# A change to a kernel

A Trainium2 kernel in raw Bass. Each change is traced through the code before it is run; then its result is given, and at the end why.

## The inputs

From the reference program:

~~~python
kernel_name = 'mk_gnn_resnorm_d4_gnn_r64_0a89d3'
~~~

The reference program's inputs, by name, type and shape:

~~~text
x: float32 [100000, 48]
src: int32 [25000]
dst: int32 [25000]
edge_attr_40: float32 [25000, 40]
edge_attr_48: float32 [25000, 48]
edge_weight: float32 [25000]
node_type_119: int32 [100000]
node_vec: float32 [100000]
L0_gnn_eps: float32 [1]
L1_gnn_W: float32 [48, 48]
L1_gnn_b: float32 [48]
L2_gnn_W: float32 [48, 48]
L2_gnn_b: float32 [48]
L3_gnn_W1: float32 [48, 40]
L3_gnn_b1: float32 [48]
L3_gnn_W2: float32 [48, 48]
L3_gnn_b2: float32 [48]
L3_gnn_emb: float32 [119, 32]
L3_gnn_adaptW: float32 [32, 32]
L3_gnn_gamma: float32 [48]
L3_gnn_beta: float32 [48]
~~~

## The kernel

This version passes the check below. Parts that the changes do not touch are left out, as marked.

~~~python
from contextlib import ExitStack, contextmanager
import concourse.bass as bass
from concourse import mybir
P = 128
D = 48
N = 100000
CN = 784
NP = P * CN
E = 25000
CE = 196
EP = P * CE
R = 28
H = 14
NBLK = CE // R
DBLK = CN // R
PER = DBLK // NBLK
XW = 52
YW = D + 1
RW = 99
DIS, PLACE = D + 49, D + 50
A_DIM = 40
EW = 91
Z = 120
# ... lines 24 to 30 stand in the diff
MESSAGES = {2 * (c - 1) if c < 13 else GROUPS: c for c in range(2, 14)}
AT_START = {0: 2, 1: 3, 2: 4, 3: 5, 4: 6, 5: 7, 8: 11}
AT_END = {5: 8, 6: 9, 7: 10, 8: 12, 9: 13}
SKIP = float(1 << 20)
# ... lines 35 to 40 left out
class Count:
    def __init__(self, sem, step=1):
        self.sem, self.step, self.n, self.turn = sem, step, 0, 0
    def add(self):
        self.n += self.step
        return self.step
    def up(self, times=1):
        self.n += self.step * times
        return self.now()
    def now(self):
        return self.turn + self.n
def sort_turns():
    now, turns = 0, []
# ... lines 54 to 59 left out
        now = (now + min(m, 8)) % 2
# ... lines 61 to 64 left out
        before = {c: c.n for c in per}
# ... lines 66 to 73 left out
def bass_gnn(nc, A, OUT):
    ALU, ACT, X = mybir.AluOpType, mybir.ActivationFunctionType, mybir.AxisListType.X
    ctx = ExitStack()
    with ctx:
        def sb(name, shape, dt=F32):
            return ctx.enter_context(nc.sbuf_tensor(name, shape, dt))
        def sem(name):
            return ctx.enter_context(nc.semaphore(name))
# ... lines 82 to 103 left out
        GX = sb("GX", [P, CE, RW - D])
# ... lines 105 to 109 left out
        sq = sb("sq", [P, 2, R, D])
# ... lines 111 to 113 left out
        hT = sb("hT", [98, 2, 512])
        w1c = sb("w1c", [98, 96])
        mu = sb("mu", [P, 2, R])
        var = sb("var", [P, 2, R])
        std = sb("std", [P, 2, R])
# ... lines 119 to 133 left out
        nv = sb("nv", [P, CE])
# ... lines 135 to 138 left out
        ident = sb("ident", [P, P])
# ... lines 140 to 148 left out
        zcol = sb("zcol", [P, 1])
        ztb = sb("ztb", [CE // 2, 2, P], BF16)
        logit = sb("logit", [Z, Z])
        rows = sb("rows", [P, 3, D])
# ... lines 153 to 159 stand in the diff
        zero1 = sb("zero1", [P, 1])
        flag = sb("flag", [1, 2], I32)
        stage = sumb[:, :, 0:H * D].rearrange("p h (c d) -> p h c d", d=D)
        stage1 = sumb[:, :, 0:H * YW].rearrange("p h (c d) -> p h c d", d=YW)
        sums = sumb[:, :, :].rearrange("p h (d c) -> p h d c", d=D)
        su = sub[:, :, :].rearrange("p h w -> p (h w)")[:, 0:R * D].rearrange("p (c d) -> p c d", d=D)
        terms = sub[:, :, :].rearrange("p h (d c) -> p h d c", d=D)
        gflat = GX[:, :, :].rearrange("p c w -> p (c w)")
        iota = gflat[:, 0:CN // 2].bitcast(I16)
        ohc = gflat[:, 400:400 + 2 * CN].bitcast(BF16).rearrange("p (h c) -> p h c", h=4)
        ohp = gflat[:, 3000:3000 + 4 * P].bitcast(BF16).rearrange("p (a h c) -> p a h c", a=2, h=4)
        away = gflat[:, 3600:3600 + 4 * P].bitcast(BF16).rearrange("p (a h c) -> p a h c", a=2, h=4)
        lane = gflat[:, 4200:4200 + P]
        minus = gflat[:, 2000:2000 + CE]
        colf = gflat[:, 2300:2300 + CE]
        parf = gflat[:, 2500:2500 + CE]
# ... lines 176 to 181 stand in the diff
        pos = gflat[:, 7000:7000 + SORT_C].bitcast(I32)
        aez = gflat[0:G, 6800:6800 + Z]
        dflat = din[:, :, :].rearrange("p h w -> p (h w)")
        eaG = dflat[0:A_DIM, 0:H * P]
# ... lines 186 to 191 left out
        masked = sq[:, :, :, :].rearrange("p h c d -> p (h c d)")[:, 1600:1600 + 8 * Z].rearrange("p (c z) -> p c z", z=Z)
# ... lines 193 to 197 left out
        cum = gflat[:, 7300:7300 + CN]
        none = gflat[:, 8100:8100 + CN]
        deg = gflat[:, 8900:8900 + CN]
        ring4 = ring[:, :, :, :].rearrange("p h c w -> p (h c w)")[:, 0:4 * H * D].rearrange(
            "p (h c d) -> p h c d", h=4, d=D)
        back = gflat[:, 0:2 * H * RW].rearrange("p (h c w) -> p h c w", h=2, w=RW)
        put4 = zs[:, :].bitcast(I32)
        PS = ctx.enter_context(nc.psum_tensor("PS", [P, 8 * 512], F32))
        psT0, psT1, psA, psB, psC, psO0, psG, psS = (PS[:, k * 512:(k + 1) * 512] for k in range(8))
        psT = [psT0, psT1]
        psO = [psO0, psA, psB, psC, psS]
# ... lines 209 to 219 stand in the diff
            "dve", "act", "pool",
            "look", "flag", "g_ld", "g_ask", "g_turned", "g_dve", "g_pool", "g_sorted", "g_places", "g_fill",
            "g_rows", "g_trans", "g_copied", "g_ea", "g_st", "g_free",
            "consts", "edges", "ea48", "init", "spread", "returned", "pool_turns", "pe_turns",
            "hot", "lane_ready", "lane_hot", "counted", "deg_done", "col_ready", "xa_ld0", "xa_ld1", "xa_done",
            "ld0", "ld1", "in_free", "out_ready", "st0", "st1", "short_done",
            "centered", "squared", "var_ready", "std_ready",
            "fill0", "fill1", "ring_free", "scanned", "xs_free", "sc0", "sc1",
            "rows_ready", "rows_new", "idx_ready",
            "h_ready", "trans", "hT_ready", "mm", "mm_used", "ask_act", "act_done", "ask_pe", "pe_done",
            "mlp_ld0", "mlp_ld1", "mlp_ld2", "mlp_ld3", "mlp_free", "hots", "mlp_t", "mlp_a", "mlp_o", "mlp_g",
# ... lines 231 to 237 stand in the diff
                    "srt_st", "srt_ld", "rb_st0", "rb_st1", "rb_ld0", "rb_ld1", "h2_st", "srt_in", "zt_st", "z_ld0", "z_ld1",
                    "h2_fill0", "h2_fill1", "h2_fill2", "h2_fill3") + ROWS
        def views(*names):
            return [Count(S[n], 16 if n in FROM_DMA else 1) for n in names]
        block = ctx.enter_context(nc.Block())
        @block.sync
        def _(sp):
            consts, edges, ea48, look = views("consts", "edges", "ea48", "look")
            for to, of in ((dstI[:, :], A["dst"][1:EP + 1]), (t0[:, :].bitcast(I32), A["dst"][2:EP + 2])):
                sp.dma_start(to, of.rearrange("(p c) -> p c", p=P)).then_inc(look.sem, look.add())
            for to, name in ((ident[:], "ident"), (iota, "iota"), (iotaz[:], "iotaz"), (identb[:], "identb"),
                             (w1b[:], "w1b"), (w2b[:], "w2b"), (embT, "embT"), (adT, "adT"), (psgn[:], "psgn"), (pos, "pos")):
                sp.dma_start(to, A[name]).then_inc(consts.sem, consts.add())
            sp.wait_ge(S["w1c"], 3)
            for a in range(2):
                f, d = slice(a * A_DIM, (a + 1) * A_DIM), slice(a * D, (a + 1) * D)
                sp.dma_start(wm1[f, d], A["wm1"]).then_inc(consts.sem, consts.add())
                sp.dma_start(bm1[d, :], A["bm1"]).then_inc(consts.sem, consts.add())
                sp.dma_start(wm2[d, d], A["wm2"][0:D, :]).then_inc(consts.sem, consts.add())
                sp.dma_start(wm2[2 * D:2 * D + 1, d], A["wm2"][D:D + 1, :]).then_inc(consts.sem, consts.add())
            for at, of in ((0, 0), (D + 1, D)):
                sp.dma_start(w1c[at:at + D, :], A["w1b"][of:of + D, :]).then_inc(consts.sem, consts.add())
            sp.dma_start(w1c[2 * D + 1:2 * D + 2, :], A["w1b"][2 * D:2 * D + 1, :]).then_inc(consts.sem, consts.add())
            for j, name in enumerate(("b2", "gamma", "beta")):
                sp.dma_start(rows[:, j, :], A[name].broadcast_to([P, D])).then_inc(consts.sem, consts.add())
            sp.dma_start(c2e[:, :], A["eps"].broadcast_to([P, 1])).then_inc(consts.sem, consts.add())
            def sort_edges():
# ... lines 265 to 272 left out
                with loop(sp, CE // H, {g_rows: 1, g_ea: 1, g_st: 5}) as c:
                    cols = bass.ds(c * H, H)
                    sp.wait_ge(g_rows.sem, g_rows.up())
                    for of, table in ((A_DIM + D, SRC_D[1:EP + 1]), (A_DIM + D + 1, DST_D[1:EP + 1])):
                        sp.dma_start(table.rearrange("(p c) -> p c", p=P)[:, cols], ring[:, 0, :, of].bitcast(I32),
                                     allow_slow_non_contiguous=True).then_inc(g_st.sem, g_st.add())
                    sp.dma_start(EW_D.rearrange("(p c) -> p c", p=P)[:, cols], ring[:, 0, :, A_DIM + D + 2],
                                 allow_slow_non_contiguous=True).then_inc(g_st.sem, g_st.add())
# ... lines 281 to 287 left out
                for table, name in ((SRC_D, "src"), (DST_D, "dst")):
                    for at in (0, EP + 1):
                        sp.dma_start(table[at:at + 1], A[name][at:at + 1]).then_inc(g_st.sem, g_st.add())
                sp.wait_ge(g_st.sem, g_st.now())
            def load_edges(src, dst, weight, ea):
                n, m = edges.n, ea48.n
                for to, of in ((srcI[:, :], src[1:EP + 1]), (dstI[:, :], dst[1:EP + 1]),
                               (t0[:, :].bitcast(I32), dst[2:EP + 2]), (cnt[:, :].bitcast(I32), dst[0:EP]),
                               (ew, weight)):
                    sp.dma_start(to, of.rearrange("(p c) -> p c", p=P)).then_inc(edges.sem, edges.add())
# ... lines 298 to 302 left out
            unsorted = sp.value_load(flag[0:1, 0:1], min_val=0, max_val=1)
            with sp.If(unsorted != 0):
                sort_edges()
                load_edges(SRC_D, DST_D, EW_D, EA48_D)
# ... lines 307 to 312 stand in the diff
            def xa_load(h, k):
                sp.dma_start(din[:, h, :], blk(A["xaux"], k, XW).rearrange("p c d -> p (c d)")
                    ).then_inc(xld[h].sem, xld[h].add())
            def xa_store(h, k):
                sp.wait_ge(col_ready.sem, col_ready.up())
                sp.dma_start(blk(XA, k, XW).rearrange("p c d -> p (c d)"), din[:, h, :]
                    ).then_inc(st[h].sem, st[h].add())
            xa_load(0, 0)
            xa_load(1, 1)
            for i in range(DBLK // 2 - 1):
                for h in range(2):
                    xa_store(h, 2 * i + h)
                for h in range(2):
                    sp.wait_ge(st[h].sem, st[h].now())
# ... lines 327 to 329 left out
            for h in range(2):
                sp.wait_ge(st[h].sem, st[h].now())
            sp.sem_inc(S["xa_done"], 1)
            in_free, out_ready = views("in_free", "out_ready")
            def load(h, k, table, w):
                sp.wait_ge(in_free.sem, in_free.up())
                sp.dma_start(din[:, h, 0:R * w], blk(table, k, w).rearrange("p c d -> p (c d)")
                    ).then_inc(ld[h].sem, ld[h].add())
            def store(h, k, tables):
                sp.wait_ge(out_ready.sem, out_ready.up())
                for buf, table in tables:
                    sp.dma_start(blk(table, k, buf.shape[3]), buf[:, h, :, :]).then_inc(st[h].sem, st[h].add())
            def dense(table, w, tables, before=None):
# ... lines 343 to 353 left out
                for h in range(2):
                    sp.wait_ge(st[h].sem, st[h].now())
# ... lines 356 to 368 left out
            sp.wait_ge(S["zt_st"], 16 * 2)
            def edge_features(of):
                counts = mld + z_ld + [mfree, z_free]
                before = [m.n for m in counts]
                for k in range(GROUPS):
                    sp.wait_ge(z_free.sem, z_free.up())
# ... lines 375 to 400 left out
        def _(pool):
            fill, sc = views("fill0", "fill1"), views("sc0", "sc1")
# ... lines 403 to 407 left out
            def gather_turn(table, w, of, c, **skip):
                h = c % 2
                pool.wait_ge(ring_free.sem, ring_free.up())
                for t in range(H):
                    pool.indirect_dma_start(
                        ring[:, h, t, 0:w], None, table,
                        bass.IndirectOffsetOnAxis(ap=of[:, c * H + t:c * H + t + 1], axis=0), **skip
                            ).then_inc(fill[h].sem, fill[h].add())
            rows, xs_free = views(*ROWS), views("xs_free")[0]
# ... lines 417 to 502 left out
        def _(act):
            own, = views("act")
            fill = views("fill0", "fill1")
            spread, returned = views("spread", "returned")
            centered, var_ready, rows_new, scanned = views("centered", "var_ready", "rows_new", "scanned")
# ... lines 508 to 512 left out
            trans, ask = views("trans", "ask_act")
# ... lines 514 to 529 left out
            def squares(units):
                for h, u in units:
                    act.wait_ge(centered.sem, centered.up())
                    nc.scalar.activation(sq[:, h, :, :], u, ACT.Square).then_inc(S["squared"], 1)
            def roots(units, scale=1.0 / D):
                for h, u in units:
                    act.wait_ge(var_ready.sem, var_ready.up())
                    nc.scalar.activation(std[:, h, :], var[:, h, :], ACT.Sqrt, bias=lneps[:, 0:1],
                                         scale=scale).then_inc(S["std_ready"], 1)
            def norm(units, scale=1.0 / D):
                squares(units)
                roots(units, scale)
            def evacuate(groups=range(4), tall=96):
                for g in groups:
                    w = 256 if g == 3 else 512
                    act.wait_ge(trans.sem, trans.up())
                    nc.scalar.activation(hT[0:tall, g % 2, 0:w], psT[g % 2][0:tall, 0:w], ACT.Copy
                                         ).then_inc(S["hT_ready"], 1)
# ... lines 548 to 557 left out
            pair = [(0, du[:, 0, :, :]), (1, du[:, 1, :, :])]
            xld = views("xa_ld0", "xa_ld1")
            def degrees(k):
                for h in range(2):
                    act.wait_ge(xld[h].sem, xld[h].up())
                    rows_of, cols = din[:, h, :].rearrange("p (c w) -> p c w", w=XW), bass.ds((k + h) * R, R)
                    nc.scalar.activation(rows_of[:, :, D + 2], cum[:, cols], ACT.Copy).then_inc(own.sem, own.add())
                    nc.scalar.activation(rows_of[:, :, D + 3], deg[:, cols], ACT.Copy).then_inc(own.sem, own.add())
# ... lines 566 to 583 left out
            act.wait_ge(S["zt_ready"], 1)
            for a in range(2):
                act.dma_start(ZT[a * (CE // 2):(a + 1) * (CE // 2), :], ztb[:, a, :]).then_inc(S["zt_st"], 16)
# ... lines 587 to 655 left out
            for c in range(CE // H):
                h, cols = c % 2, slice(c * H, (c + 1) * H)
# ... lines 658 to 664 left out
                act.dma_start(recv[:, cols, :], ring[:, h, :, :]).then_inc(rec_st[h].sem, rec_st[h].add())
            to_stage(XS, 6, (1,))
            fill[0].n = fill[1].n = CE // 2 * 16
            rb_ld, h2_ready = views("rb_ld0", "rb_ld1"), views("h2_ready")[0]
# ... lines 669 to 684 stand in the diff
                act.dma_start(by_src[:, cols, :], ring[:, h, :, :]).then_inc(rb_st[h].sem, rb_st[h].add())
                nc.scalar.activation(nv[:, cols], ring[:, h, :, 2 * D], ACT.Copy).then_inc(own.sem, own.add())
                nc.scalar.activation(put4[:, cols], ring[:, h, :, PLACE], ACT.Copy).then_inc(own.sem, own.add())
                act.wait_ge(own.sem, own.now())
# ... lines 689 to 703 stand in the diff
                                     ).then_inc(own.sem, own.add())
                act.wait_ge(own.sem, own.now())
            def load_back(c, h):
                act.dma_start(back[:, h, :, :], by_src[:, bass.ds(c * H, H), :]).then_inc(rb_ld[h].sem, rb_ld[h].add())
            h2_rows = H2.rearrange("(p c) d -> p c d", p=P)
            for h in range(2):
                act.wait_ge(rb_st[h].sem, rb_st[h].now())
# ... lines 711 to 714 left out
            for i in range(NBLK):
                evacuate()
                cols = bass.ds(i * R, R)
                act.wait_ge(h2_ready.sem, h2_ready.up())
                act.dma_start(h2_rows[:, cols, :], M[:, cols, :]).then_inc(h2_st.sem, h2_st.add())
            for i in range(NBLK):
                norm(pair[:1])
                if i in SRC_PAIRS:
                    dense_pair()
            act.wait_ge(h2_st.sem, h2_st.now())
            ring_read.n = 2 * CE // H
            def terms_of(c, h, last=False):
                act.wait_ge(ring_read.sem, ring_read.up())
                if c + 4 < CE // H:
                    refill(c % 4)
                    act.sem_inc(S["h2_free"], 1)
                act.wait_ge(centered.sem, centered.up())
                nc.scalar.activation(sq[:, h, 0:H, :], du[:, h, 0:H, :], ACT.Square).then_inc(S["squared"], 1)
                before(c, h)
                act.wait_ge(var_ready.sem, var_ready.up())
                nc.scalar.activation(std[:, h, 0:H], var[:, h, 0:H], ACT.Sqrt, bias=lneps[:, 0:1],
                                     scale=1.0 / D).then_inc(S["std_ready"], 1)
# ... lines 737 to 753 stand in the diff
                    nc.scalar.activation(sq[:, 0, 0:H, :], halfP, ACT.Square).then_inc(S["squared"], 1)
                    act.wait_ge(var_ready.sem, var_ready.up())
                    nc.scalar.activation(std[:, 0, 0:H], var[:, 0, 0:H], ACT.Sqrt, bias=lneps[:, 0:1], scale=1.0 / D
                                         ).then_inc(S["std_ready"], 1)
# ... lines 758 to 762 left out
        def _(pe):
            T = nc.tensor
            hot, ask, h_ready, hT_ready, mm_used = views("hot", "ask_pe", "h_ready", "hT_ready", "mm_used")
            ld = views("ld0", "ld1")
            pe.wait_ge(S["consts"], 16 * 25)
            pe.wait_ge(S["init"], 1)
            def flip():
                pe.wait_ge(ask.sem, ask.up())
                T.transpose(psG[0:D + 1, 0:P], tail[:, :], ident[:, :]).then_inc(S["pe_done"], 1)
            def flip_back(at):
                pe.wait_ge(ask.sem, ask.up())
                T.transpose(psG[:, P:P + D + 1], shT[:, at:at + P], ident[0:D + 1, 0:D + 1]).then_inc(S["pe_done"], 1)
            def product(blocks, weights, w=D):
                tall = D + w
                def turn(k):
                    rows_of, h = blocks[k // 4]
                    g = k % 4
                    if g == 0 and h is not None:
                        pe.wait_ge(ld[h].sem, ld[h].up())
                    for j in range(2 if g == 3 else 4):
                        at = 2 * (4 * g + j) * w
                        last = T.transpose(psT[g % 2][0:tall, j * P:(j + 1) * P], rows_of[:, at:at + tall], ident[:, :])
                    last.then_inc(S["trans"], 1)
                turn(0)
                turn(1)
                for k in range(4 * len(blocks)):
                    g = k % 4
                    pe.wait_ge(hT_ready.sem, hT_ready.up())
                    used = mm_used.up()
                    if k < 2:
                        pe.wait_ge(mm_used.sem, used)
                    elif k >= 5:
                        pe.wait_ge(mm_used.sem, used - 3)
                    for j in range(2 if g == 3 else 4):
                        last = T.matmul(psO[k % 5][:, j * 96:(j + 1) * 96], hT[0:tall + 1, g % 2, j * P:(j + 1) * P],
                                        weights[:, :], start=True, stop=True)
                    last.then_inc(S["mm"], 1)
                    if k + 2 < 4 * len(blocks):
                        turn(k + 2)
            def sort_edges():
                g_ask, g_rows, g_copied = views("g_ask", "g_rows", "g_copied")
                for n in sort_turns()[0]:
                    pe.wait_ge(g_ask.sem, g_ask.up())
                    for h in range(2):
                        last = T.transpose(psT[0][:, h * P:(h + 1) * P], (vb, va)[n][:, h * P:(h + 1) * P], ident[:, :])
                    last.then_inc(S["g_turned"], 1)
# ... lines 809 to 821 left out
            T.matmul(psG[0:G, 0:Z], adT, embT, start=True, stop=True).then_inc(S["pe_done"], 1)
            pe.wait_ge(ask.sem, ask.up())
            T.matmul(psG[0:Z, 0:Z], embT, aez, start=True, stop=True).then_inc(S["pe_done"], 1)
# ... lines 825 to 828 left out
            def count_edges(g, start, stop):
# ... lines 830 to 832 left out
                for c in range(2):
                    last = T.matmul((psA, psB)[c][:, 0:CN // 2], ohp[:, lane_hot.n % 2, g, :],
                                    ohc[:, g, c * (CN // 2):(c + 1) * (CN // 2)],
                                    start=start, stop=stop, skip_group_check=True)
                last.then_inc(S["counted"], 1)
# ... lines 838 to 846 left out
            for n in sort_turns()[0]:
                pe.wait_ge(ask.sem, ask.up())
                for h in range(2):
                    last = T.transpose(psT[0][:, h * P:(h + 1) * P], (vb, va)[n][:, h * P:(h + 1) * P], ident[:, :])
                last.then_inc(S["pe_done"], 1)
            pe.wait_ge(ask.sem, ask.up())
            for a in range(2):
                last = T.transpose(psT[0][0:CE // 2, a * P:(a + 1) * P], zs[:, a * (CE // 2):(a + 1) * (CE // 2)], ident[:, :])
            last.then_inc(S["pe_done"], 1)
# ... lines 856 to 864 left out
            def hidden(k):
                pe.wait_ge(mld[k % 3].sem, mld[k % 3].up(2))
                pe.sem_inc(S["pe_turns"], 1)
                T.matmul(psA[0:2 * D, :], wm1[:, :], eaT[k % 3], start=True, stop=True).then_inc(S["mlp_t"], 1)
            def factors(k):
# ... lines 870 to 872 left out
                for c in range(min(8, CE - 8 * k)):
                    bank = ((psB, psC), (psO[0], psS))[k % 2][c // 4]
                    last = T.matmul(bank[:, c % 4 * Z:(c % 4 + 1) * Z], zT[:, k % 2, c * P:(c + 1) * P], logit[:, :],
                                    start=True, stop=True)
                last.then_inc(S["mlp_o"], 1)
                pe.wait_ge(ma.sem, ma.up())
                for j in range(4):
                    last = T.matmul((psG, psT[1])[k % 2][:, j * 2 * D:(j + 1) * 2 * D],
                                    h1T[:, k % 2, j * P:(j + 1) * P], wm2[:, :], start=True, stop=True)
                last.then_inc(S["mlp_g"], 1)
# ... lines 883 to 887 left out
            flip()
            flip_back(0)
            su_rows = su[:, :, :].rearrange("p c d -> p (c d)")
            def products(weights):
# ... lines 892 to 904 stand in the diff
        def _(dve):
            V = nc.vector
            own, = views("dve")
            def one(instruction):
                instruction.then_inc(own.sem, own.add())
                dve.wait_ge(own.sem, own.now())
            def along(t, w=D):
                return t.unsqueeze(2).broadcast_to([P, t.shape[1], w])
            def down(t, n=R):
                return t.unsqueeze(1).broadcast_to([P, n, t.shape[1]])
            act_done, pe_done = views("act_done", "pe_done")
            ld, st, rows_in = views("ld0", "ld1"), views("st0", "st1"), views(*ROWS)
            squared, std_ready, mm, counted = views("squared", "std_ready", "mm", "counted")
            mm_used, spread, returned = views("mm_used", "spread", "returned")
            fill = views("fill0", "fill1")
# ... lines 920 to 923 left out
                dve.sem_inc(S["ask_pe"], 1)
                dve.wait_ge(pe_done.sem, pe_done.up())
            V.memset(hT[:, :, :], 1.0).then_inc(own.sem, own.add())
            V.memset(lneps[:, :], EPS).then_inc(own.sem, own.add())
# ... lines 928 to 933 stand in the diff
            V.memset(maskC[:, :, 0:1], 0.0).then_inc(own.sem, own.add())
            V.memset(MG[:, 0:1, :], 0.0).then_inc(own.sem, own.add())
            dve.wait_ge(S["consts"], 16 * 25)
            one(V.tensor_scalar(c2e[:, :], c2e[:, :], 2.0, None, ALU.add))
            one(V.tensor_tensor(t1[:, 0:Z], ident[:, 0:Z], iotaz[:, :], ALU.mult))
            one(V.tensor_reduce(zcol[:, :], t1[:, 0:Z], X, ALU.add))
            one(V.tensor_scalar(rows[:, 0, :], rows[:, 0, :], 0.0, None, ALU.max))
            one(V.tensor_reduce(mu[:, 0, 0:1], rows[:, 0, :], X, ALU.add))
            one(V.scalar_tensor_tensor(rbc[:, :], mu[:, 0, 0:1].broadcast_to([P, D]), -1.0 / D, rows[:, 0, :],
                                       ALU.mult, ALU.add))
            dve.sem_inc(S["init"], 1)
            dve.sem_inc(mm_used.sem, mm_used.up(2))
# ... lines 946 to 958 left out
                def one(instruction):
                    instruction.then_inc(own.sem, own.add())
                    dve.wait_ge(own.sem, own.now())
# ... lines 962 to 1121 left out
            def scan(h, by):
                part = slice(h * D * (H + 1), (h + 1) * D * (H + 1))
# ... lines 1124 to 1160 left out
            def counts(of):
                one(V.tensor_tensor_scan(cnt[:, :], cont[:, :], of, 0.0, ALU.mult, ALU.add))
# ... lines 1163 to 1178 left out
            def norm(units, factor=None, free=False, stores=False, keep=None):
                for h, x, u, out in units:
                    V.tensor_reduce(mean[:, h, :], x, X, ALU.add).then_inc(own.sem, own.add())
                dve.wait_ge(own.sem, own.now())
                for h, x, u, out in units:
                    V.scalar_tensor_tensor(u, along(mean[:, h, :]), -1.0 / D, x, ALU.mult, ALU.add
                                           ).then_inc(S["centered"], 1)
                for h, x, u, out in units:
                    dve.wait_ge(squared.sem, squared.up())
                    if free:
                        dve.sem_inc(S["in_free"], 1)
                    V.tensor_reduce(var[:, h, :], sq[:, h, :, :], X, ALU.add).then_inc(S["var_ready"], 1)
                for h, x, u, out in units:
                    dve.wait_ge(std_ready.sem, std_ready.up())
                    V.reciprocal(inverse[:, h, :], std[:, h, :]).then_inc(own.sem, own.add())
                    if keep:
                        V.tensor_copy(keep(h), var[:, h, :]).then_inc(own.sem, own.add())
                dve.wait_ge(own.sem, own.now())
                for h, x, u, out in units:
                    if stores:
                        dve.wait_ge(st[h].sem, st[h].now())
                    if factor is None:
                        V.tensor_tensor(out, u, along(inverse[:, h, :]), ALU.mult).then_inc(own.sem, own.add())
                    else:
                        V.scalar_tensor_tensor(out, u, factor, along(inverse[:, h, :]), ALU.mult, ALU.mult
                                               ).then_inc(own.sem, own.add())
                dve.wait_ge(own.sem, own.now())
            NORM1, NORM2 = 3, 6
            DU = [du[:, h, :, :] for h in range(2)]
            DO = [do[:, h, :, :] for h in range(2)]
            pair = [(h, DU[h], DU[h], DO[h]) for h in range(2)]
            def wide(h, w):
                return din[:, h, 0:R * w].rearrange("p (c w) -> p c w", w=w)[:, :, 0:D]
            ask_pe()
            one(V.tensor_copy(ztb[:, :, :], psT[0][0:CE // 2, 0:2 * P].rearrange("c (a p) -> c a p", a=2)))
            dve.sem_inc(S["zt_ready"], 1)
# ... lines 1215 to 1218 left out
            for i in range(NBLK):
                for q in range(PER // 2):
                    for h in range(2):
                        dve.wait_ge(ld[h].sem, ld[h].up())
                    norm([(h, wide(h, XW), DU[h], do1[:, h, :, 0:D]) for h in range(2)], factor=c2e[:, 0:1], free=True,
                         stores=True)
# ... lines 1225 to 1250 left out
            ring_read, = views("ring_read")
# ... lines 1252 to 1259 left out
            for i in range(NBLK):
                for q in range(PER // 2):
                    for h in range(2):
                        dve.wait_ge(ld[h].sem, ld[h].up())
                        taken(h, lambda g, n: wide(h, YW)[:, 8 * g:8 * g + n, :])
                        dve.wait_ge(mm_used.sem, mm_used.now())
# ... lines 1266 to 1272 left out
            for h in range(2):
                dve.wait_ge(st[h].sem, st[h].now())
            V.tensor_copy(zd[:, :], XD[:, :, D + 1].bitcast(I32)).then_inc(own.sem, own.add())
            V.tensor_copy(nv[:, :], XD[:, :, D]).then_inc(own.sem, own.add())
            V.memset(h1T, 1.0).then_inc(own.sem, own.add())
            V.memset(hT[96:98, :, :], 1.0).then_inc(own.sem, own.add())
# ... lines 1279 to 1288 left out
            dve.sem_inc(S["z_free"], 2)
# ... lines 1290 to 1292 left out
            def one_hots(k):
# ... lines 1294 to 1297 left out
                dve.sem_inc(S["z_free"], 1)
            def factors(k):
# ... lines 1300 to 1305 left out
                for c in range(n):
                    bank = ((psB, psC), (psO[0], psS))[k % 2][c // 4]
# ... lines 1308 to 1324 left out
            V.tensor_copy(GX[:, :, D], nv[:, :]).then_inc(own.sem, own.add())
# ... lines 1326 to 1330 left out
            dve.wait_ge(returned.sem, returned.up(2 * NBLK))
            carries(False)
            dve.sem_inc(S["srt_ready"], 1)
            for i in range(NBLK):
# ... lines 1335 to 1339 left out
                dve.wait_ge(mm_used.sem, mm_used.now())
# ... lines 1341 to 1366 left out
            one(V.tensor_copy(nv[:, :], cnt[:, :].bitcast(I32)))
            order(zs[:, :], keyn[:, :], nv[:, :])
# ... lines 1369 to 1371 left out
            one(V.tensor_copy(srcI[:, :], key[:, :]))
            for n in ("sc0", "sc1"):
                dve.wait_ge(S[n], 16 * CE)
            writers(key[:, :])
# ... lines 1376 to 1412 stand in the diff
            def records(h):
                dve.wait_ge(fill[h].sem, fill[h].up(H))
                V.tensor_tensor(terms[:, h, :, 1:H + 1].rearrange("p d c -> p c d"), ring[:, h, :, 0:D],
# ... lines 1416 to 1431 stand in the diff
            ask_act()
            one(V.reciprocal(t0P, t0[:, :]))
            for i in range(NBLK):
                cols = bass.ds(i * R, R)
                carried(cols)
                one(V.tensor_tensor(su[:, :, :], M[:, cols, :], along(t0P[:, cols]), ALU.mult))
                dve.sem_inc(S["h_ready"], 1)
                for g in range(4):
                    n = 4 if g == 3 else 8
                    dve.wait_ge(mm.sem, mm.up())
                    V.tensor_scalar(M[:, bass.ds(i * R + 8 * g, n), :],
                                    psO[g][:, 0:n * D].rearrange("p (c d) -> p c d", d=D), 0.0, None, ALU.max
                                    ).then_inc(mm_used.sem, mm_used.add())
                dve.wait_ge(mm_used.sem, mm_used.now())
# ... lines 1446 to 1455 left out
            rb_ld, filled = views("rb_ld0", "rb_ld1"), views("h2_fill0", "h2_fill1", "h2_fill2", "h2_fill3")
            def terms_of(c, h):
                u, o, q = du[:, h, 0:H, :], do[:, h, 0:H, :], sq[:, h, 0:H, :]
                dve.wait_ge(rb_ld[h].sem, rb_ld[h].up())
                dve.wait_ge(filled[c % 4].sem, filled[c % 4].up(H))
                V.tensor_tensor(u, ring4[:, c % 4, :, :], back[:, h, :, 0:D], ALU.add).then_inc(S["ring_read"], 1)
                dve.wait_ge(S["ring_read"], ring_read.up())
                one(V.tensor_reduce(muP[:, h, 0:H], u, X, ALU.add))
                V.scalar_tensor_tensor(u, along(muP[:, h, 0:H]), -1.0 / D, u, ALU.mult, ALU.add
                                       ).then_inc(S["centered"], 1)
                dve.wait_ge(squared.sem, squared.up())
                V.tensor_reduce(var[:, h, 0:H], q, X, ALU.add).then_inc(S["var_ready"], 1)
                one(V.tensor_tensor(u, u, back[:, h, :, D:2 * D], ALU.mult))
                dve.wait_ge(std_ready.sem, std_ready.up())
                one(V.reciprocal(srsP[:, h, 0:H], std[:, h, 0:H]))
# ... lines 1471 to 1487 stand in the diff
            one(V.tensor_scalar(t0[:, :], cnt[:, :], 1e-8, None, ALU.max))
            one(V.reciprocal(t0[:, :], t0[:, :]))
            half = halfP
            def norm_half(out):
                one(V.tensor_reduce(mu[:, 0, 0:H], half, X, ALU.add))
                V.scalar_tensor_tensor(half, along(mu[:, 0, 0:H]), -1.0 / D, half, ALU.mult, ALU.add
                                       ).then_inc(S["centered"], 1)
                dve.wait_ge(squared.sem, squared.up())
                V.tensor_reduce(var[:, 0, 0:H], sq[:, 0, 0:H, :], X, ALU.add).then_inc(S["var_ready"], 1)
                dve.wait_ge(std_ready.sem, std_ready.up())
                one(V.reciprocal(srs[:, 0, 0:H], std[:, 0, 0:H]))
                one(V.tensor_tensor(out, half, along(srs[:, 0, 0:H]), ALU.mult))
            for c in range(CE // H):
                cols = bass.ds(c * H, H)
                one(V.tensor_tensor(half, along(pre[:, cols]), down(carry[:, 0:D], H), ALU.mult))
# ... lines 1503 to 1545 left out
        now = (place >> (m - 8)) & 1 if m < 15 else 0
# ... lines 1547 to 1573 left out
~~~

## The check

Each version is built for the chip and then run in the instruction-level simulator with its race detector on. The run must end, and the outputs must be finite and agree with the reference within bounds. A version can fail by a data race, a semaphore race, a deadlock, NaN or inf, wrong values, a read of memory that it has not written, or a refusal by the build. The simulator fills memory that was never written with NaN and refuses most reads of bytes that still belong to an earlier tile. The race detector takes semaphore waits and drains, with what follows from them, as order. Queue order serves between TensorE's matmuls and transposes, except in the row-tile case below; on another engine it does not order a compute instruction's write after an earlier compute instruction's read, whatever the distance. It also counts as data races, when nothing orders them, two engines on one PSUM bank and 32-partition quadrant, reads included; two matmuls from different row tiles of one tiling mode into one bank and quadrant; and two Pool instructions in which different Q7 cores both read or both write the same 16 partitions, the cores being counted from each operand's start partition. A wait on an engine's compute instruction covers its earlier compute instructions. Most reads of SBUF or PSUM bytes last written under another tensor's name are refused, padding included.

## Change 1, to the kernel above

~~~diff
--- before.py
+++ after.py
@@ -24,7 +24,7 @@
 G = 32
 EPS = 1e-5
 SORT_C = 256
-REC_PAIRS, SRC_PAIRS, LAST_PAIRS = 6, (2, 3, 4, 5), 4
+REC_PAIRS, SRC_PAIRS, LAST_PAIRS = (0, 1, 2, 3, 4, 5, 6), (1, 2, 3, 4, 5), (2, 4)
 SORT_P = EP // SORT_C
 GROUPS = -(-CE // 8)
 EARLY = {12: 0, 13: 1}
@@ -153,7 +153,9 @@
         c2e = sb("c2e", [P, 1])
         lneps = sb("lneps", [P, 1])
         psgn = sb("psgn", [P, 8])
-        std2 = sb("std2", [P, 2, R])
+        w3 = sb("w3", [98, 96])
+        gcol = sb("gcol", [98, 1])
+        rsum = sb("rsum", [98, 2])
         sr2 = sb("sr2", [P, 2, R])
         eps2 = sb("eps2", [P, 1])
         rbc = sb("rbc", [P, D])
@@ -176,6 +178,7 @@
         tmpf = gflat[:, 2700:2700 + CE]
         embT = gflat[0:G, 6000:6000 + Z]
         adT = gflat[0:G, 6200:6200 + G]
+        vt = gflat[:, 6000:6000 + 2 * R * YW].rearrange("p (h c d) -> p h c d", h=2, d=YW)
         do1 = gflat[:, 3000:3000 + 2 * R * YW].rearrange("p (h c d) -> p h c d", h=2, d=YW)
         zT = du[:, :, :, :].rearrange("p h c d -> p (h c d)")[0:Z, 0:2 * 8 * P].rearrange(
             "p (k e) -> p k e", k=2)
@@ -209,11 +212,11 @@
         muP = psG[:, 384:384 + 2 * R].rearrange("p (h c) -> p h c", h=2)
         srsP = psG[:, 440:440 + 2 * R].rearrange("p (h c) -> p h c", h=2)
         t0P = psS[:, 0:CE]
-        rbcP, gammaP, betaP = (psS[:, CE + k * D:CE + (k + 1) * D] for k in range(3))
+        rbcP = psG[:, 180:180 + D]
+        psF = [psC, psO0, psS]
         carryP = psG[:, 384 - D:384]
         W = D * (H + 1)
-        maskC, maskT = (PS[:, at:at + W].rearrange("p (d c) -> p d c", d=D) for at in (4 * 512, 0))
-        factorP = PS[:, W:W + 2 * R * D].rearrange("p (h c d) -> p h c d", h=2, d=D)
+        maskC, maskT = (PS[:, at:at + W].rearrange("p (d c) -> p d c", d=D) for at in (4 * 512, 2 * 512))
         halfP = PS[:, W:W + H * D].rearrange("p (c d) -> p c d", d=D)
         ROWS = tuple(f"rows{c}" for c in range(CE // H))
         S = {n: sem(n) for n in (
@@ -231,7 +234,7 @@
             "mlp_used",
             "rec_ready", "rec_st0", "rec_st1", "srt_ready", "srt_st", "srt_ld",
             "rb_st0", "rb_st1", "rb_ld0", "rb_ld1", "ring_read", "h2_ready", "h2_st", "by_src", "w1c", "srt_in",
-            "zt_ready", "zt_st", "z_ld0", "z_ld1", "z_free", "h2_fill0", "h2_fill1", "h2_fill2", "h2_fill3",
+            "zt_ready", "zt_st", "z_ld0", "z_ld1", "z_free", "fin_in", "fin_ready", "h2_fill0", "h2_fill1", "h2_fill2", "h2_fill3",
             "h2_free") + ROWS}
         FROM_DMA = ("look", "g_ld", "g_fill", "g_st", "consts", "edges", "ea48", "xa_ld0", "xa_ld1", "ld0", "ld1",
                     "st0", "st1", "fill0", "fill1", "sc0", "sc1", "mlp_ld0", "mlp_ld1", "mlp_ld2", "mlp_ld3", "rec_st0", "rec_st1",
@@ -307,6 +310,13 @@
             with sp.Else():
                 load_edges(A["src"], A["dst"], A["ew"], A["ea48"])
             sp.dma_start(pos2, A["pos"]).then_inc(S["srt_in"], 16)
+            sp.wait_ge(S["w1c"], 5)
+            for a in range(2):
+                of, to = slice(a * YW, a * YW + D), slice(a * D, (a + 1) * D)
+                sp.dma_start(w3[of, to], A["ident"][0:D, 0:D]).then_inc(S["fin_in"], 16)
+                sp.dma_start(w3[a * YW + D:a * YW + D + 1, to], A["beta"]).then_inc(S["fin_in"], 16)
+                sp.dma_start(gcol[of, :], A["gamma"].rearrange("o d -> d o"), allow_slow_non_contiguous=True
+                             ).then_inc(S["fin_in"], 16)
             ld, st = views("ld0", "ld1"), views("st0", "st1")
             xld = views("xa_ld0", "xa_ld1")
             col_ready, = views("col_ready")
@@ -669,16 +679,22 @@
             rb_st, (ring_read, h2_st) = views("rb_st0", "rb_st1"), views("ring_read", "h2_st")
             by_src = RECB.rearrange("(p c) w -> p c w", p=P)
             def dense_pair():
-                squares(pair)
+                squares([(h, vt[:, h, :, 0:D]) for h in range(2)])
                 for h in range(2):
                     act.wait_ge(var_ready.sem, var_ready.up())
                     nc.scalar.activation(std[:, h, :], var[:, h, :], ACT.Sqrt, bias=lneps[:, 0:1], scale=1.0 / D
                                          ).then_inc(own.sem, own.add())
-                    nc.scalar.activation(std2[:, h, :], var[:, h, :], ACT.Sqrt, bias=eps2[:, 0:1],
+                    nc.scalar.activation(vt[:, h, :, D], var[:, h, :], ACT.Sqrt, bias=eps2[:, 0:1],
                                          scale=(1.0 + EPS) / D).then_inc(own.sem, own.add())
                     act.wait_ge(own.sem, own.now())
                     act.sem_inc(S["std_ready"], 1)
-                norm(pair)
+                    act.sem_inc(S["fin_ready"], 1)
+                for h in range(2):
+                    evacuate(tall=98)
+                squares(pair)
+                for h in range(2):
+                    act.wait_ge(var_ready.sem, var_ready.up())
+                    nc.scalar.activation(std[:, h, :], var[:, h, :], ACT.Sqrt, scale=1.0 / D).then_inc(S["std_ready"], 1)
             def records(c, h):
                 cols = bass.ds(c * H, H)
                 act.wait_ge(fill[h].sem, fill[h].up(H))
@@ -689,15 +705,12 @@
                 act.sem_inc(S["ring_free"], 1)
                 before(c, h)
                 give_back(c, h)
-            record_turn = {own: 4, scanned: 2, spread: 4, returned: 2, fill[0]: H, fill[1]: H, rb_st[0]: 1, rb_st[1]: 1}
             act.wait_ge(S["by_src"], 1)
-            for i in range(REC_PAIRS):
+            for i in range(NBLK):
                 for h in range(2):
                     records(2 * i + h, h)
-                dense_pair()
-            for i in range(NBLK - REC_PAIRS):
-                for h in range(2):
-                    records(2 * (i + REC_PAIRS) + h, h)
+                if i in REC_PAIRS:
+                    dense_pair()
             function(t0[:, :])
             def refill(h):
                 nc.scalar.activation(ring4[:, h, :, :], rows[:, 0, :].unsqueeze(1).broadcast_to([P, H, D]), ACT.Copy
@@ -737,17 +750,11 @@
                 give_back(c, h)
                 if not last:
                     load_back(c + 2, h)
-            term_turn = {own: 2, scanned: 2, spread: 4, returned: 2, centered: 2, var_ready: 2, ring_read: 2,
-                         rb_ld[0]: 1, rb_ld[1]: 1}
-            for i in range(LAST_PAIRS):
-                for h in range(2):
-                    terms_of(2 * i + h, h)
-                dense_pair()
-            for i in range(NBLK - 1 - LAST_PAIRS):
-                for h in range(2):
-                    terms_of(2 * (i + LAST_PAIRS) + h, h)
-            for h in range(2):
-                terms_of(CE // H - 2 + h, h, True)
+            for i in range(NBLK):
+                for h in range(2):
+                    terms_of(2 * i + h, h, i == NBLK - 1)
+                if i in LAST_PAIRS:
+                    dense_pair()
             for c in range(CE // H):
                 for _ in range(2):
                     act.wait_ge(centered.sem, centered.up())
@@ -892,13 +899,37 @@
                 for i in range(NBLK):
                     pe.wait_ge(h_ready.sem, h_ready.up())
                     product([(su_rows, None)], weights)
+            fin_ready, = views("fin_ready")
+            def finals(pairs):
+                for n in range(2 * pairs):
+                    rows_of = vt[:, n % 2, :, :].rearrange("p c d -> p (c d)")
+                    pe.wait_ge(fin_ready.sem, fin_ready.up())
+                    def turn(g):
+                        for j in range(2 if g == 3 else 4):
+                            at = 2 * (4 * g + j) * YW
+                            last = T.transpose(psT[g % 2][0:98, j * P:(j + 1) * P], rows_of[:, at:at + 98], ident[:, :])
+                        last.then_inc(S["trans"], 1)
+                    turn(0)
+                    turn(1)
+                    for g in range(4):
+                        pe.wait_ge(hT_ready.sem, hT_ready.up())
+                        pe.wait_ge(mm_used.sem, mm_used.up() - 1)
+                        for j in range(2 if g == 3 else 4):
+                            last = T.matmul(psF[(4 * n + g) % 3][:, j * 96:(j + 1) * 96], hT[0:98, g % 2, j * P:(j + 1) * P],
+                                            w3[:, :], start=True, stop=True)
+                        last.then_inc(S["mm"], 1)
+                        if g < 2:
+                            turn(g + 2)
             products(w1b)
             flip()
             flip_back(1)
             flip()
+            finals(len(REC_PAIRS))
             flip()
             flip_back(0)
             products(w2b)
+            finals(len(SRC_PAIRS))
+            finals(len(LAST_PAIRS))
             flip()
             flip_back(0)
         @block.vector
@@ -928,6 +959,8 @@
             V.memset(w1c[32:64, :], 0.0).then_inc(S["w1c"], 1)
             V.memset(wm1[:, :], 0.0).then_inc(S["w1c"], 1)
             V.memset(wm2[:, :], 0.0).then_inc(S["w1c"], 1)
+            V.memset(w3[:, :], 0.0).then_inc(S["w1c"], 1)
+            V.memset(gcol[:, :], 1.0).then_inc(S["w1c"], 1)
             V.memset(eps2[:, :], EPS * EPS).then_inc(own.sem, own.add())
             V.memset(zero1[:, :], 0.0).then_inc(own.sem, own.add())
             V.memset(mask[:, :, 0:1], 0.0).then_inc(own.sem, own.add())
@@ -1376,37 +1409,68 @@
             one(V.memset(t0[:, :], 1.0))
             counts(t0[:, :])
             V.memset(maskT[:, :, 0:1], 0.0).then_inc(own.sem, own.add())
+            dve.wait_ge(S["fin_in"], 16 * 6)
             V.tensor_copy(rbcP, rbc[:, :]).then_inc(own.sem, own.add())
-            V.tensor_copy(gammaP, rows[:, 1, :]).then_inc(own.sem, own.add())
-            one(V.tensor_copy(betaP, rows[:, 2, :]))
+            one(V.tensor_scalar(w3[:, :], w3[:, :], gcol[:, 0:1], None, ALU.mult))
+            w3b = w3[:, :].rearrange("p (b d) -> p b d", b=2)
+            one(V.tensor_reduce(rsum[:, :], w3b, X, ALU.add))
+            one(V.scalar_tensor_tensor(w3b, rsum[:, :].unsqueeze(2).broadcast_to([98, 2, D]), -1.0 / D, w3b,
+                                       ALU.mult, ALU.add))
             dve.sem_inc(S["by_src"], 1)
+            fin_banks = [0]
             def dense_pair():
                 for h in range(2):
                     dve.wait_ge(ld[h].sem, ld[h].up())
-                    V.tensor_tensor(DU[h], wide(h, D), down(rbcP), ALU.add).then_inc(S["centered"], 1)
+                    V.tensor_tensor(vt[:, h, :, 0:D], wide(h, D), down(rbcP), ALU.add).then_inc(S["centered"], 1)
                 for h in range(2):
                     dve.wait_ge(squared.sem, squared.up())
                     dve.sem_inc(S["in_free"], 1)
                     V.tensor_reduce(var[:, h, :], sq[:, h, :, :], X, ALU.add).then_inc(S["var_ready"], 1)
                 for h in range(2):
                     dve.wait_ge(std_ready.sem, std_ready.up())
-                    V.reciprocal(srsP[:, h, :], std[:, h, :]).then_inc(own.sem, own.add())
-                    V.reciprocal(sr2[:, h, :], std2[:, h, :]).then_inc(own.sem, own.add())
-                dve.wait_ge(own.sem, own.now())
-                for h in range(2):
-                    V.tensor_tensor(DU[h], DU[h], along(srsP[:, h, :]), ALU.mult).then_inc(own.sem, own.add())
-                    one(V.tensor_tensor(sr2[:, h, :], sr2[:, h, :], std[:, h, :], ALU.mult))
-                for h in range(2):
-                    V.tensor_tensor(factorP[:, h, :, :], along(sr2[:, h, :]), down(gammaP), ALU.mult
+                    V.reciprocal(sr2[:, h, :], vt[:, h, :, D]).then_inc(own.sem, own.add())
+                    V.tensor_scalar(mu[:, h, :], var[:, h, :], EPS, D * EPS * EPS, ALU.mult, ALU.add
                                     ).then_inc(own.sem, own.add())
                 dve.wait_ge(own.sem, own.now())
                 for h in range(2):
-                    V.scalar_tensor_tensor(DU[h], factorP[:, h, :, :], 1.0, DU[h], ALU.add, ALU.mult).then_inc(own.sem, own.add())
+                    V.tensor_tensor(sr2[:, h, :], sr2[:, h, :], std[:, h, :], ALU.mult).then_inc(own.sem, own.add())
                 dve.wait_ge(own.sem, own.now())
                 for h in range(2):
-                    V.tensor_tensor(DU[h], DU[h], down(betaP), ALU.add).then_inc(own.sem, own.add())
+                    scaled = []
+                    def part(g):
+                        n = 4 if g == 3 else 8
+                        bank = psF[(fin_banks[0] + g) % 3][:, 0:n * D].rearrange("p (c d) -> p c d", d=D)
+                        return bank, slice(8 * g, 8 * g + n)
+                    def scale(g):
+                        bank, cols = part(g)
+                        dve.wait_ge(mm.sem, mm.up())
+                        V.tensor_tensor(bank, bank, along(sr2[:, h, cols]), ALU.mult).then_inc(own.sem, own.add())
+                        scaled.append(own.now())
+                    def add(g):
+                        bank, cols = part(g)
+                        dve.wait_ge(own.sem, scaled[g])
+                        V.tensor_tensor(DU[h][:, cols, :], bank, vt[:, h, cols, 0:D], ALU.add
+                                        ).then_inc(mm_used.sem, mm_used.add())
+                    scale(0)
+                    for g in range(1, 4):
+                        scale(g)
+                        add(g - 1)
+                    add(3)
+                    fin_banks[0] += 4
+                    dve.wait_ge(mm_used.sem, mm_used.now())
+                    dve.sem_inc(S["centered"], 1)
+                for h in range(2):
+                    dve.wait_ge(squared.sem, squared.up())
+                    one(V.tensor_reduce(var[:, h, :], sq[:, h, :, :], X, ALU.add))
+                    V.tensor_tensor(var[:, h, :], var[:, h, :], mu[:, h, :], ALU.add).then_inc(S["var_ready"], 1)
+                for h in range(2):
+                    dve.wait_ge(std_ready.sem, std_ready.up())
+                    V.reciprocal(srsP[:, h, :], std[:, h, :]).then_inc(own.sem, own.add())
                 dve.wait_ge(own.sem, own.now())
-                norm(pair, stores=True)
+                for h in range(2):
+                    dve.wait_ge(st[h].sem, st[h].now())
+                    V.tensor_tensor(DO[h], DU[h], along(srsP[:, h, :]), ALU.mult).then_inc(own.sem, own.add())
+                dve.wait_ge(own.sem, own.now())
                 for h in range(2):
                     st[h].n += 16
                 dve.sem_inc(S["out_ready"], 2)
@@ -1416,16 +1480,12 @@
                                 along(ring[:, h, :, DIS]), ALU.mult).then_inc(S["ring_read"], 1)
                 dve.wait_ge(S["ring_read"], ring_read.up())
                 summed(h, 2)
-            pair_turn = {ld[0]: 1, ld[1]: 1, st[0]: 1, st[1]: 1, squared: 4, std_ready: 4}
-            PAIR = 4 + 4 + 2 + 2 + 2 + NORM2
-            record_turn = {fill[0]: H, fill[1]: H, spread: 4, ring_read: 2}
-            for i in range(REC_PAIRS):
+            for i in range(NBLK):
                 for h in range(2):
                     records(h)
-                dense_pair()
-            for i in range(NBLK - REC_PAIRS):
-                for h in range(2):
-                    records(h)
+                if i in REC_PAIRS:
+                    dense_pair()
+            one(V.memset(hT[96:98, :, :], 1.0))
             dve.wait_ge(returned.sem, returned.up(2 * NBLK))
             carries(True)
             one(V.tensor_copy(t0[:, :], cnt[:, :]))
@@ -1471,17 +1531,13 @@
                 one(V.tensor_tensor(terms[:, h, :, 1:H + 1].rearrange("p d c -> p c d"), u, along(srsP[:, h, 0:H]),
                                     ALU.mult))
                 summed(h, 2)
-            term_turn = {own: 8, fill[0]: H, fill[1]: H, spread: 4, ring_read: 2, squared: 2, std_ready: 2,
-                         rb_ld[0]: 1, rb_ld[1]: 1}
-            for i in range(LAST_PAIRS):
+            for i in range(NBLK):
+                if i == NBLK - 1:
+                    counts(nv[:, :])
                 for h in range(2):
                     terms_of(2 * i + h, h)
-                dense_pair()
-            for i in range(NBLK - LAST_PAIRS):
-                if i == NBLK - LAST_PAIRS - 1:
-                    counts(nv[:, :])
-                for h in range(2):
-                    terms_of(2 * (i + LAST_PAIRS) + h, h)
+                if i in LAST_PAIRS:
+                    dense_pair()
             dve.wait_ge(returned.sem, returned.up(2 * NBLK))
             carries(False)
             one(V.scalar_tensor_tensor(cnt[:, :], pre[:, :], carry[:, D:D + 1], cnt[:, :], ALU.mult, ALU.add))
~~~

### Trace

1. The diff, in order.
- Constants: `REC_PAIRS` becomes seven indices, `SRC_PAIRS` five, `LAST_PAIRS` two.
- SBUF: `std2` goes; `w3` [98,96], `gcol` [98,1] and `rsum` [98,2] come.
- `vt`, a view of GX at flat columns 6000 to 8744 (2*28*49 = 2744).
- PSUM: `rbcP` moves to psG 180:228, `psF = [psC, psO0, psS]` (banks 4, 5, 7), `maskT` moves to columns 1024:1744 (banks 2, 3), `factorP` goes.
- Semaphores `fin_in` and `fin_ready`.
- Sync: six DMAs into w3 and gcol after `w1c` reaches 5.
- ACT: new `dense_pair` with two `evacuate(tall=98)`; loops restructured.
- PE: `finals(pairs)`, called with 7, 5 and 2.
- DVE: two memsets, w3 preparation, a new `dense_pair` with `fin_banks`, an hT ones restore, loops restructured.

2. Pair totals. NBLK = 196/28 = 7 and DBLK = 784/28 = 28, so 14 pairs are due. New: 7+5+2 = 14. Old: 6+4+4 = 14. Each finals call does `2 * pairs` units: 14, 10, 4. The counts agree across ACT, PE and the printed DVE loops. The DVE SRC loop is in left-out lines, but ACT's `if i in SRC_PAIRS` shows its place.

3. Are the new weights loaded over cleared memory? The memsets of w1c[32:64], wm1, wm2, w3 and gcol each add 1 on one engine: total 5. The older wait of 3 still covers the first three, and `sp.wait_ge(S["w1c"], 5)` covers the new ones. Each `a` issues three DMAs, six in all, and DVE waits `16 * 6`, the full sum. w3 rows 0:48 and 49:97 get the identity, rows 48 and 97 get beta. gcol keeps 1 on rows 48 and 97. Every element is written before `tensor_scalar`. The scaling, reduction and centering each go through `one`, so their chain is ordered, and the first `dense_pair` on ACT follows `by_src`. This closes.

4. Transposes. `at = 2*(4g+j)*49` runs from 0 to 2*13*49 = 1274, with 98 columns ending at 1372 = 28*49. Each pair has its 48 values plus column D, written by the ACT Sqrt. ACT increments `fin_ready` after waiting on `own`, and its earlier wait on `var_ready` brings DVE's writes of vt into the order. The output is 98 partitions and 512 fp32 columns at most, within one bank.

5. hT and psT reuse inside a unit. Evacuating group 2 into hT[0] waits for its transpose, which PE issues after matmul 0. The transpose of group 2 into psT0 comes after `hT_ready` for group 0. The next unit's turn(0) follows the wait for group 3. These orders hold. hT rows 96:98 are overwritten by the 98-tall copies; `one(V.memset(hT[96:98, :, :], 1.0))` restores them before `products(w2b)`, after all mm waits of the record phase. This closes.

6. PSUM residents. `rbcP` at psG 180:228 misses the flips (0:128 and 128:177), carryP (336:384), muP (384:440) and srsP (440:496). maskT in banks 2 and 3 is outside psT and psF. products(w2b) writes psA and psB, but the old maskT in banks 0 and 1 was overwritten by product transposes as well; any re-clearing is in left-out lines. `t0P` in psS is written after the record finals, and products of one block use k = 0..3, hence psO[0..3] without psS.

7. Flow control on `mm_used`. DVE starts it with 2 and adds one for each freed group. For global group m (from 0), PE's `mm_used.up() - 1` is m, so PE needs m-2 frees, that is, groups through m-3 released. With three rotating banks this is exact, provided both sides name the same bank. In `dense_pair`, only a finished `add` increments `mm_used`.

8. Do both sides name the same bank? PE uses `psF[(4 * n + g) % 3]`, with `for n in range(2 * pairs)` restarting at 0 in every call. DVE uses `psF[(fin_banks[0] + g) % 3]`, with `fin_banks = [0]` set once and `fin_banks[0] += 4` for each half.
- First call, unit 0: PE 0,1,2,0; DVE 0,1,2,0.
- Middle, unit 7: PE 28%3 = 1; DVE 28%3 = 1.
- Last, unit 13: PE 52%3 = 1; DVE 52%3 = 1.
- After it, DVE holds 14*4 = 56.

The second call starts with n = 0. PE uses 0,1,2,0, that is, banks 4, 5, 7, 4. DVE has 56%3 = 2, so it uses 2,0,1,2, that is, banks 7, 4, 5, 7. `fin_banks` is a new name, so any reset would stand in the diff, and none does. The offset of 2 stays for all ten units. Before the third call DVE holds 56+40 = 96, and 96%3 = 0, so LAST agrees again.

9. Does some wait still separate the mismatched accesses? In the second call's first unit, DVE `scale(0)` waits for mm of group 0 and then reads and writes bank 7. PE group 2 writes bank 7 after `hT_ready` for group 2 and `mm_used >= m`, which needs frees only through the group before this call. ACT's evacuation of group 2 depends on PE transposes, not on `scale(0)`. Thus PE group 2 does not wait for `scale(0)`, and `scale(0)` waits only for group 0. No order exists between a TensorE write and a VectorE read-write of bank 7, quadrants 0 to 3. The Trainium skill's PSUM page says that two engines on one bank and quadrant at once raise a collision and must be guarded with semaphores by bank × quadrant.

10. The other pairs. `scale(1)` waits for group 1 and takes bank 4, where group 0 lies. Group 3 also writes bank 4, and needs group 0's free, which is `add(0)`. DVE issues `add(0)` after `scale(1)`, so group 3's write is not held by completion of `scale(1)` except as far as a wait on a later DVE instruction covers the earlier one; that pair is ordered. The bank 7 pair is not. Values are wrong too: `scale(0)` uses stale contents of psS or group 2's product in place of group 0's.

11. Remaining places. ACT's second Sqrt overwrites std after `var_ready`, which follows DVE's completed use of std in sr2. The `mu` term is not rewritten by the second phase until its `var` addition. The store wait `st[h].now()` stands before DO is written. Whether GX beyond column 6000 is idle in the record phase depends partly on left-out lines, so it carries no verdict.

12. Ranking. The bank mismatch in the SRC pairs is certain by arithmetic. It first shows as an unordered PE write against DVE's `scale(0)` on bank 7, which the detector reports on every schedule. The wrong numbers would only show in the later output comparison. Record-phase pairs agree, and no earlier fault is established. The forecast is a data race in the second `finals` call.

Verdict before the run: it fails with a data race (chance of passing: 4 in 100).

### Result

The version failed with a data race.

~~~text
PsumBankConflict: PSUM bank conflict (core 0): PE WRITE(PS) and the earlier DVE WRITE(PS) both use PSUM bank 7, partitions 0-31, and nothing orders them: the earlier instruction is DVE instruction #2013 and engine PE is only synchronized with DVE instructions through #2006.
Prior Instruction I-15981 : DVE TensorTensor wait:S[mm]>=225 out=[dt.float32@PS_set+3584:[[4096, 128], [1, 384]]] in=[dt.float32@PS_set+3584:[[4096, 128], [1, 384]], dt.float32@sr2_set:[[56, 128], [1, 8], [0, 48]]] op=AluOpType.mult  update:S[dve]++1
Current Instruction I-10783 :  PE Matmult wait:S[mm_used]>=226 out=[dt.float32@PS_set+3584:[[4096, 128], [1, 96]]] in=[dt.float32@w3_set:[[96, 98], [1, 96]], dt.float32@hT_set:[[1024, 98], [1, 128]]] start_tensor_calc=True stop_tensor_calc=True tile_size=(128, 128) tile_position=(0, 0) 
~~~

## Trying a fix

Steps 8 and 9 found this fault. The earlier DVE multiply, `S[mm]>=225`, is `scale(0)` of the first SRC unit on bank 7. The PE matmul, `S[mm_used]>=226`, is that unit's group 2 in `psF[2]`. PE restarted `n`, while `fin_banks` stood at 56. The repair continues one count.

~~~diff
--- before.py
+++ after.py
@@ -901,6 +901,9 @@
                     product([(su_rows, None)], weights)
             fin_ready, = views("fin_ready")
+            fin_units = [0]
             def finals(pairs):
-                for n in range(2 * pairs):
+                first = fin_units[0]
+                fin_units[0] += 2 * pairs
+                for n in range(first, fin_units[0]):
                     rows_of = vt[:, n % 2, :, :].rearrange("p c d -> p (c d)")
                     pe.wait_ge(fin_ready.sem, fin_ready.up())
~~~

PE now starts the SRC call at unit 14 and the LAST call at unit 24, matching 56 and 96 in `fin_banks`; both starts are even, so `n % 2` still picks the right half of `vt`. Each bank is reused only after its `add`. Group 0 of SRC now takes psS, last read as `t0P` in waited instructions. Main risk: a fault hidden in left-out lines, such as the moved `maskT`, which overlaps `halfP`, or the life of `vt` inside GX. Chance of passing: 72 in 100.

The patched version passed the check.

The pass confirms that continuing PE's unit count removes the conflict and that the outputs agree; the patched version was not run on a chip. The patch cures the fault: it renames the banks on PE and adds no wait, so the overlap and the change stay whole. LAST, whose start already agreed, still starts in `psF[0]`. That `t0P` was the last read of psS before SRC rests partly on left-out lines.

## Why change 1 failed

The rule that decides the case is the Trainium skill's on PSUM: two engines on one bank and quadrant must be ordered by semaphores, kept by bank and quadrant. A credit in `mm_used` gives that order only if both engines name the same bank for the same group.

Before the change the pairs' final arithmetic had no matmul, and in the printed w2b product loop both sides take `psO[g]` afresh for each block, with no bank index carried between calls.

A chip would be harmed (not run): DVE scales a bank that does not hold its group, so values are wrong whatever the timing.

The trace in hindsight. The cause was reached before the run, in steps 8 and 9, and those deciding steps hold. The wrong values of step 10 share this cause and are gone in the patched version. Steps 2, 6 and 11 left parts to unprinted lines, and step 6 did not place maskC (columns 2048 to 2767, banks 4 and 5) against psF. The patched version's pass settles, for the simulator, the doubts over GX beyond column 6000 and the PSUM residents.

To carry over. When two engines each compute a rotating bank index for a credit scheme, check that both name the same bank at every call boundary. A restart on one side alone changes nothing only where the groups counted so far by the other side are a multiple of the number of banks: here 56 is not a multiple of 3, and 96 is.
